# A change to a kernel

A Trainium2 kernel in Tile. Each change is traced through the code before it is run; then its result is given, and at the end why.

## The inputs

From the reference program:

~~~python
kernel_name = 'mk_adaln_d2_jaxref_r8_fb59f9'
~~~

The reference program's inputs, by name, type and shape:

~~~text
L0_attn_x: float32 [32, 256, 128]
L0_attn_w_dk: float32 [128, 128]
L0_attn_b_dk: float32 [128]
L0_attn_w_dv: float32 [128, 128]
L0_attn_b_dv: float32 [128]
L0_attn_w_uk: float32 [128, 128]
L0_attn_b_uk: float32 [128]
L0_attn_w_uv: float32 [128, 128]
L0_attn_b_uv: float32 [128]
L0_attn_w_o: float32 [128, 128]
L0_attn_b_o: float32 [128]
L0_ffn_gate_w: float32 [128, 8]
L0_ffn_w1: float32 [8, 128, 512]
L0_ffn_w2: float32 [8, 512, 128]
L0_ffn_w3: float32 [8, 128, 512]
L0_c: float32 [32, 128]
L0_wmod: float32 [128, 768]
L1_attn_in_proj_w: float32 [512, 128]
L1_attn_out_proj_w: float32 [128, 256]
L1_attn_conv_w_f: float32 [256, 4]
L1_attn_conv_b_f: float32 [256]
L1_attn_x_proj_w_f: float32 [40, 256]
L1_attn_dt_w_f: float32 [256, 8]
L1_attn_dt_b_f: float32 [256]
L1_attn_A_log_f: float32 [256, 16]
L1_attn_D_f: float32 [256]
L1_attn_conv_w_b: float32 [256, 4]
L1_attn_conv_b_b: float32 [256]
L1_attn_x_proj_w_b: float32 [40, 256]
L1_attn_dt_w_b: float32 [256, 8]
L1_attn_dt_b_b: float32 [256]
L1_attn_A_log_b: float32 [256, 16]
L1_attn_D_b: float32 [256]
L1_attn_ln1_g: float32 [128]
L1_attn_ln1_b: float32 [128]
L1_attn_ln_g: float32 [128]
L1_attn_ln_b: float32 [128]
L1_attn_kan_coef: float32 [2, 128, 128, 8]
L1_ffn_gate_w: float32 [128, 8]
L1_ffn_gate_b: float32 [8]
L1_ffn_w1: float32 [8, 128, 512]
L1_ffn_b1: float32 [8, 512]
L1_ffn_w2: float32 [8, 512, 128]
L1_ffn_b2: float32 [8, 128]
L1_c: float32 [32, 128]
L1_wmod: float32 [128, 768]
~~~

## The kernel

This version passes the check below. Parts that the changes do not touch are left out, as marked.

~~~python
import itertools
import math
from contextlib import ExitStack
import numpy as np
import concourse.bacc as bacc
import concourse.bass as bass
import concourse.tile as tile
from concourse import mybir
from concourse.bass_utils import run_bass_kernel_spmd
from concourse.masks import make_identity, make_upper_triangular
F32 = mybir.dt.float32
U32 = mybir.dt.uint32
AF = mybir.ActivationFunctionType
ALU = mybir.AluOpType
AX = mybir.AxisListType
PSUM = bass.MemoryType.PSUM
DRAM = bass.MemoryType.DRAM
P = 128
D = 128
T = 256
H = 16
DH = 8
HP = 32
E = 8
FF = 512
NF = FF // P
CAP = 80
LAST = 16
FIN_X, FIN_G, FIN_S = D, 2 * D, 3 * D
FIN = 3 * D + 1
CHUNKS = 7 * (4,) + (2, 2)
BR = 2 * P
WID = D + 2
WBUF = 3
ROW = 2 * FF + NF * D
DI = 256
NB = DI // P
# ... lines 38 to 44 left out
MOD = 6 * D
SA, CA, GA, SB, CB, GB = range(6)
ROUND = 12582912.0
BIG = 1.0e30
MANUAL = {mybir.EngineType.PE, mybir.EngineType.Activation, mybir.EngineType.DVE, mybir.EngineType.Pool}
TURN = 6.283185
COLS = {}
for _name, _n in (
    ("b_dk", 1), ("b_dv", 1),
# ... lines 54 to 59 left out
def body(ctx: ExitStack, tc: tile.TileContext, a: dict, out: bass.AP):
    nc = tc.nc
    n_b = a["x"].shape[0]
    n_t = n_b * T // P
    n_p = n_b // 2
    def pool(stack, name, bufs=1, space=None):
        return stack.enter_context(tc.tile_pool(name=name, bufs=bufs, **({"space": space} if space else {})))
# ... lines 67 to 69 left out
    ident = const.tile([P, P], F32, tag="ident", name="ident")
    make_identity(nc, ident)
    mhalf = const.tile([P, 4], F32, tag="mhalf", name="mhalf")
# ... lines 73 to 77 left out
    def col(name, i=0, n=1):
        at = COLS[name][0] + i
        return cols[:, at : at + n]
    iota_e = const.tile([P, E], F32, tag="iota_e", name="iota_e")
    nc.gpsimd.iota(iota_e[:], pattern=[[1, E]], base=0, channel_multiplier=0, allow_small_or_imprecise_dtypes=True)
    xs = []
# ... lines 84 to 88 left out
    mods = []
    with ExitStack() as st:
        mp = pool(st, "modp", 2)
        mps = pool(st, "modps", 2, PSUM)
        for layer in range(2):
            wmod = mp.tile([P, MOD], F32, tag="wmod", name="wmod")
            nc.sync.dma_start(wmod[:], a[f"wmod{layer}"])
            cT = mp.tile([P, n_b], F32, tag="cT", name="cT")
            nc.sync.dma_start(cT[:], a[f"cT{layer}"])
            sc = mp.tile([P, n_b], F32, tag="sc", name="sc")
            nc.scalar.activation(sc[:], cT[:], AF.Silu)
            mod = mp.tile([n_b, MOD], F32, tag="mod", name="mod")
            for half in range(2):
                ps = mps.tile([n_b, MOD // 2], F32, tag="ps", name="ps")
                cut = slice(half * MOD // 2, (half + 1) * MOD // 2)
                nc.tensor.matmul(ps[:], sc[:], wmod[:, cut], start=True, stop=True)
                nc.vector.tensor_copy(mod[:, cut], ps[:])
            for which in (CA, CB):
                cut = mod[:, which * D : (which + 1) * D]
                nc.vector.tensor_scalar(cut, cut, 1.0, None, ALU.add)
            for which in (GA, GB):
                cut = mod[:, which * D : (which + 1) * D]
                sign = mp.tile([n_b, D], F32, tag="sign", name="sign")
                nc.vector.tensor_scalar(sign[:], cut, 0.0, 2.0, ALU.is_ge, ALU.mult)
                nc.vector.tensor_scalar(sign[:], sign[:], -1.0, None, ALU.add)
                size = mp.tile([n_b, D], F32, tag="size", name="size")
                nc.scalar.activation(size[:], cut, AF.Abs)
                nc.vector.tensor_scalar(size[:], size[:], 0.25, None, ALU.max)
                nc.vector.tensor_tensor(cut, sign[:], size[:], ALU.mult)
# ... lines 118 to 136 stand in the diff
    def tiles(t, n):
        return t.rearrange("p (b t) d -> p b t d", b=n)
    def transposed(ps, src, n):
        for t in range(n):
            nc.tensor.transpose(ps[:, t * P : (t + 1) * P], src[:, t, :], ident[:])
    names, named = itertools.count(), ""
    def over_e(v, n):
        return v.unsqueeze(2).to_broadcast([P, n, E])
    def restart(prefix):
        nonlocal names, named
        names, named = itertools.count(), prefix
    def wide(pl, n=n_t):
        k = f"{named}w{next(names)}"
        return pl.tile([P, n, E], F32, tag=k, name=k)
    def thin(pl, n=n_t):
        k = f"{named}t{next(names)}"
        return pl.tile([P, n], F32, tag=k, name=k)
    def first_max(pl, v, n=n_t):
        m = thin(pl, n)
        nc.vector.tensor_reduce(m[:], v[:], AX.X, ALU.max)
        eq = wide(pl, n)
        nc.vector.tensor_tensor(eq[:], v[:], over_e(m[:], n), ALU.is_equal)
        at = wide(pl, n)
        nc.vector.tensor_scalar(at[:], eq[:], -float(E), float(E), ALU.mult, ALU.add)
        nc.vector.tensor_tensor(at[:], at[:], iota_e[:].unsqueeze(1).to_broadcast([P, n, E]), ALU.add)
        first = thin(pl, n)
        nc.vector.tensor_reduce(first[:], at[:], AX.X, ALU.min)
        nc.vector.tensor_tensor(eq[:], at[:], over_e(first[:], n), ALU.is_equal)
        return m, eq
    upper = const.tile([P, P], F32, tag="upper", name="upper")
# ... lines 167 to 175 stand in the diff
        nc.vector.tensor_copy(tots[:], ps[:].rearrange("p (t e) -> p e t", e=E))
        cont = pl.tile([P, E, n], F32, tag=f"cont{k}", name=f"cont{k}")
        nc.gpsimd.memset(cont[:], 1.0)
        nc.gpsimd.memset(cont[:, :, 0:1], 0.0)
        so_far = pl.tile([P, E, n], F32, tag=f"sofar{k}", name=f"sofar{k}")
        nc.vector.tensor_tensor_scan(
            so_far[:].rearrange("p e t -> p (e t)"),
            cont[:].rearrange("p e t -> p (e t)"),
            tots[:].rearrange("p e t -> p (e t)"),
            0.0,
            ALU.mult,
# ... lines 187 to 193 stand in the diff
    n_blocks = 2 * n_tok // BR + E - 1
    layer0 = ctx.enter_context(ExitStack())
    rc = pool(layer0, "r_const")
    rh = pool(layer0, "r_h")
    rt = pool(layer0, "r_t")
    rs = pool(layer0, "r_s", 2)
    gate0 = rc.tile([P, E], F32, tag="gate0", name="gate0")
# ... lines 201 to 205 left out
    blank = rc.tile([P, FILL, WID], F32, tag="blank", name="blank")
    nc.gpsimd.memset(blank[:], 0.0)
    nc.gpsimd.memset(blank[:, :, D : D + 1], float(4 * n_tok))
    def blanked(part, parts):
        n = room // P // FILL // parts
        flat = rows_in[0:room, :].rearrange("(p a k) w -> p a (k w)", p=P, k=FILL)
        ins = nc.scalar.dma_start(
            flat[:, part * n : (part + 1) * n, :],
            blank[:].rearrange("p k w -> p (k w)").unsqueeze(1).to_broadcast([P, n, FILL * WID]),
        )
        blanks.append(ins.ins.name)
        if part == 0:
            nc.scalar.dma_start(rows_in[room:, :].rearrange("(p k) w -> p k w", k=2), blank[:, 0:2, :])
    ids = rc.tile([P, n_t], F32, tag="ids", name="ids")
    nc.gpsimd.iota(ids[:], pattern=[[P, n_t]], base=0, channel_multiplier=1, allow_small_or_imprecise_dtypes=True)
    ids2 = rc.tile([P, n_t], F32, tag="ids2", name="ids2")
    nc.gpsimd.tensor_scalar(ids2[:], ids[:], float(n_tok), None, ALU.add)
    filled = rc.tile([P, E], F32, tag="filled", name="filled")
    nc.gpsimd.iota(
        filled[:], pattern=[[n_tok, E]], base=-1, channel_multiplier=0, allow_small_or_imprecise_dtypes=True
    )
# ... lines 227 to 233 stand in the diff
        for b in blanks if group == "in" else ():
            tc.add_manual_dep(ins, b, sync, reason="blank rows first")
        groups[group].append(ins.name)
# ... lines 237 to 243 stand in the diff
        lg = rt.tile([P, n, E], F32, tag=k + "lg", name="lg")
        for i in range(n // 4):
            p = first // 2 + i
            mod = rs.tile([P, 2, 2 * D], F32, tag="mod", name="mod")
# ... lines 248 to 265 stand in the diff
                )
            nc.vector.tensor_copy(lg[:, 4 * i : 4 * i + 4, :].rearrange("p t e -> p (t e)"), ps[:, : 4 * E])
            yield
        restart(k)
        mag = wide(rt, n)
        nc.scalar.activation(mag[:], lg[:], AF.Abs)
        def multiplier(to, m, base):
            far = wide(rt, n)
            nc.vector.tensor_tensor(far[:], mag[:], over_e(m[:], n), ALU.max)
            diff = wide(rt, n)
            nc.vector.tensor_tensor(diff[:], lg[:], over_e(m[:], n), ALU.subtract)
            nc.vector.scalar_tensor_tensor(far[:], far[:], 0.02, diff[:], ALU.mult, ALU.add)
            nc.vector.tensor_scalar(far[:], far[:], 0.0, None, ALU.is_ge)
            ex = wide(rt, n)
            nc.vector.tensor_tensor(ex[:], base[:], over_e(m[:], n), ALU.subtract)
            nc.scalar.activation(ex[:], ex[:], AF.Exp)
            nc.vector.tensor_tensor(ex[:], ex[:], far[:], ALU.mult)
            tot = thin(rt, n)
            nc.vector.tensor_reduce(tot[:], ex[:], AX.X, ALU.add)
            nc.vector.reciprocal(to, tot[:])
        of_t = slice(2 * first, 2 * first + n)
        for to, of in zip(hs, (ids, ids2)):
            nc.gpsimd.tensor_copy(to[:, :, D], of[:, of_t])
        m1, hot1 = first_max(rt, lg, n)
        yield
        multiplier(hs[0][:, :, D + 1], m1, lg)
        yield
        rest = wide(rt, n)
        nc.vector.tensor_scalar(rest[:], hot1[:], -BIG, None, ALU.mult)
        nc.vector.tensor_tensor(rest[:], rest[:], lg[:], ALU.add)
        m2, hot2 = first_max(rt, rest, n)
        yield
        multiplier(hs[1][:, :, D + 1], m2, rest)
# ... lines 299 to 305 stand in the diff
        nc.vector.tensor_tensor(
            at[:], before[:].rearrange("p e t -> p t e"), within.rearrange("p (t e) -> p t e", e=E), ALU.add
        )
        rows_at = []
        for i, hot_i in enumerate((hot1, hot2)):
            nc.vector.tensor_tensor(hot_i[:], hot_i[:], at[:], ALU.mult)
            row = thin(rt, n)
            nc.vector.tensor_reduce(row[:], hot_i[:], AX.X, ALU.add)
            row_u = rt.tile([P, n], U32, tag=f"{k}row{i}", name=f"{k}row{i}")
            nc.vector.tensor_copy(row_u[:], row[:])
            rows_at.append(row_u)
        yield
        for t in range(n):
            for row_u, h in zip(rows_at, hs):
# ... lines 320 to 324 left out
                )
            yield
    with ExitStack() as st:
# ... lines 328 to 496 stand in the diff
                )
# ... lines 498 to 533 stand in the diff
        op = pool(st, "b_op", 4)
        ps_m = pool(st, "b_psm", 2, PSUM)
        ps_h = pool(st, "b_psh", 2, PSUM)
        ps_o = pool(st, "b_pso", 2, PSUM)
# ... lines 538 to 541 left out
            iota_k[:], pattern=[[1, n_blocks]], base=0, channel_multiplier=0, allow_small_or_imprecise_dtypes=True
        )
        empty = bc.tile([P, E], F32, tag="empty", name="empty")
# ... lines 545 to 551 stand in the diff
        nc.vector.tensor_tensor(blocks[:], filled[:], empty[:], ALU.subtract)
        nc.vector.tensor_scalar(blocks[:], blocks[:], 1.0 / BR, 0.5 - 0.5 / BR, ALU.mult, ALU.add)
        nc.vector.tensor_scalar(blocks[:], blocks[:], ROUND, None, ALU.add)
# ... lines 555 to 558 left out
        nc.vector.tensor_tensor(
            past[:],
            iota_k[:].unsqueeze(2).to_broadcast([P, n_blocks, E]),
            upto[:].unsqueeze(1).to_broadcast([P, n_blocks, E]),
            ALU.is_ge,
        )
        of = thin(bc, n_blocks)
        nc.vector.tensor_reduce(of[:], past[:], AX.X, ALU.add)
        nc.vector.tensor_tensor(past[:], past[:], blocks[:].unsqueeze(1).to_broadcast([P, n_blocks, E]), ALU.mult)
        at = thin(bc, n_blocks)
        nc.vector.tensor_reduce(at[:], past[:], AX.X, ALU.add)
        nc.vector.tensor_tensor(at[:], iota_k[:], at[:], ALU.subtract)
        nc.vector.tensor_scalar(at[:], at[:], float(P), None, ALU.mult)
        nc.vector.scalar_tensor_tensor(at[:], of[:], float(n_tok // 2), at[:], ALU.mult, ALU.add)
        nc.vector.tensor_scalar(at[:], at[:], float(room // 2), iota_p[:], ALU.min, ALU.add)
# ... lines 574 to 587 left out
        for j in range(n_blocks):
# ... lines 589 to 610 left out
            hT = bp.tile([P, BR], F32, tag="hT", name="hT")
# ... lines 612 to 625 left out
            for t in range(2):
                for c in range(NF):
                    f = 2 * FF + c * D
                    nc.tensor.matmul(
# ... lines 630 to 634 left out
                        skip_group_check=True,
# ... lines 636 to 656 left out
    rt = pool(ctx, "d_rt")
    def choose(c, bank):
# ... lines 659 to 675 left out
        _, hot = first_max(rt, pr, n)
        flat_hot = hot[:].rearrange("p t e -> p (t e)")
        yield
        ps = bank()
# ... lines 680 to 696 left out
        before = rt.tile([P, n, E], F32, tag="before", name="before")
        nc.vector.tensor_tensor(before[:].rearrange("p t e -> p e t"), upto[:], tots[:], ALU.subtract)
        yield
        ps = bank()
        nc.tensor.matmul(ps[:, :P], flat_hot, upper[:], start=True, stop=False, skip_group_check=True)
        nc.tensor.matmul(
# ... lines 703 to 707 left out
            skip_group_check=True,
# ... lines 709 to 715 left out
    with ExitStack() as st:
        wc = pool(st, "wc")
        sp = pool(st, "c_sp", 2)
# ... lines 719 to 722 left out
        ps_y = pool(st, "c_psy", 1, PSUM)
        ps_m = pool(st, "c_psm", 1, PSUM)
        y_bank = ps_y.tile([P, 2, T], F32, tag="y", name="y")
        m_bank = ps_m.tile([P, 2, T], F32, tag="m", name="m")
        turns = iter(range(10**6))
# ... lines 728 to 765 left out
        for i in range(2 * NB):
# ... lines 767 to 772 left out
            nc.vector.tensor_scalar(skip[:, i, :], ident[:], col("D", i), None, ALU.mult)
        das = []
        for d in range(2):
            das.append([wc.tile([P, 2, 2, T], F32, tag=f"da{d}{i}", name=f"da{d}{i}") for i in range(3)])
# ... lines 777 to 783 left out
        nc.vector.tensor_scalar(turn[:, 0:1], col("ln_g"), 1.0 / (2 * math.pi), None, ALU.mult)
        nc.vector.tensor_scalar(turn[:, 1:2], col("ln_b"), 1.0 / (2 * math.pi), None, ALU.mult)
# ... lines 786 to 788 left out
        def half_bank():
            return m_bank[:, next(turns) % 2, :]
        def vector_of(mod, i):
# ... lines 792 to 817 stand in the diff
            of_two = sp.tile([P, 2, 2, D], F32, tag="of_two", name="of_two", bufs=1)
            for i in range(2):
                of_i = rows_out[i * n_tok + b * T : i * n_tok + (b + 1) * T, :]
                reads("out", nc.sync.dma_start(of_two[:, i], of_i.rearrange("(t p) d -> p t d", p=P)))
            gb = sp.tile([P, D], F32, tag="gb0", name="gb0", bufs=1)
            nc.sync.dma_start(gb[:], mods[0][b, GB * D : (GB + 1) * D].partition_broadcast(P))
            mod = sp.tile([P, 2 * D], F32, tag="mod_a", name="mod_a", bufs=1)
            nc.sync.dma_start(mod[:], mods[1][b, 0 : 2 * D].partition_broadcast(P))
            yield
            nc.gpsimd.tensor_tensor(of_two[:, 0], of_two[:, 0], of_two[:, 1], ALU.add)
            nc.gpsimd.tensor_tensor(of_two[:, 0], of_two[:, 0], vector_of(gb, 0), ALU.mult)
            yield
# ... lines 830 to 841 stand in the diff
            nc.scalar.activation(oT[:], ps[:], AF.Identity, scale=col("ln1_g"), bias=col("ln1_b"))
            yield
            sz = sp.tile([P, NB, T], F32, tag="sz", name="sz", bufs=3)
            for n in range(NB):
                ps = half_bank()
                at = DI + n * P
                nc.tensor.matmul(ps[:], in_w[:, at : at + P], oT[:], start=True, stop=True)
                nc.scalar.copy(sz[:, n, :], ps[:])
            yield
            xc = sp.tile([P, 2, NB, T], F32, tag="xc", name="xc")
            for d in range(2):
                for n in range(NB):
                    ps = half_bank()
                    for c in range(DC - 1, -1, -1):
                        s = DC - 1 - c
                        to = ps[:, s:T] if d == 0 else ps[:, 0 : T - s]
                        of = oT[:, 0 : T - s] if d == 0 else oT[:, s:T]
                        nc.tensor.matmul(
                            to, taps[:, d, n, c, :], of, start=(s == 0), stop=(c == 0), skip_group_check=True
                        )
                    nc.scalar.activation(xc[:, d, n, :], ps[:], AF.Identity, bias=col("conv_b", d * NB + n))
# ... lines 863 to 867 left out
            for d in range(2):
                for i in range(2):
                    ps = half_bank()
                    for n in range(NB):
                        nc.tensor.matmul(
# ... lines 873 to 877 left out
                            skip_group_check=True,
# ... lines 879 to 882 left out
            for d in range(2):
                ps = half_bank()
                for n in range(NB):
                    nc.tensor.matmul(
# ... lines 887 to 891 left out
                        skip_group_check=True,
# ... lines 893 to 910 left out
            ready[b] = h, sz, xc, dt, u, bc
        FRONT = 25
        def back(b, h, ys):
            x = row_of(b)
            mod = sp.tile([P, 4 * D], F32, tag="mod_b", name="mod_b")
            nc.sync.dma_start(mod[:], mods[1][b, GA * D : (GB + 1) * D].partition_broadcast(P))
            ps = half_bank()
            for t in range(2):
                for i in range(2 * NB):
                    nc.tensor.matmul(
# ... lines 921 to 925 left out
                        skip_group_check=True,
                    )
# ... lines 928 to 934 stand in the diff
            nc.scalar.activation(w[:], ps[:], AF.Identity, scale=turn[:, 0:1], bias=turn[:, 1:2])
            yield
# ... lines 937 to 939 left out
            for cut in halves:
# ... lines 941 to 943 left out
                nc.scalar.activation(m[:, cut], r[:, cut], AF.Identity, bias=rounds[:, 0:1])
                nc.scalar.activation(m[:, cut], m[:, cut], AF.Identity, bias=rounds[:, 1:2])
                yield
                nc.gpsimd.tensor_tensor(r[:, cut], r[:, cut], m[:, cut], ALU.subtract)
# ... lines 948 to 950 left out
            for cut in halves:
                nc.scalar.activation(r[:, cut], r[:, cut], AF.Sin, scale=TURN)
                nc.scalar.activation(m[:, cut], m[:, cut], AF.Sin, scale=-TURN, bias=halfpi[:])
            yield
            for k in range(0, GRID, 2):
                ps = half_bank()
                for t in range(2):
                    for i in (k, k + 1):
                        for j, of in enumerate((m, r)):
                            nc.tensor.matmul(
                                ps[:, t * D : (t + 1) * D],
                                of[:, i, t * P : (t + 1) * P],
# ... lines 963 to 965 left out
                                skip_group_check=True,
# ... lines 967 to 969 left out
            nc.gpsimd.tensor_tensor(h[:], h[:], vector_of(mod, 0), ALU.mult)
            nc.gpsimd.tensor_tensor(x, x, h[:], ALU.add)
            to = slice(b * T, (b + 1) * T)
            fin = fin_d[to, :].rearrange("(t p) w -> p t w", p=P)
            ins = nc.sync.dma_start(out_rows[to, :].rearrange("(t p) d -> p t d", p=P), x)
            stored.append(ins.ins.name)
            nc.sync.dma_start(fin[:, :, FIN_X : FIN_X + D], x)
# ... lines 977 to 983 stand in the diff
            yield
            ps = half_bank()
            transposed(ps, h2, 2)
            h2T = one.tile([P, T], F32, tag="h2T", name="h2T")
            nc.scalar.copy(h2T[:], ps[:])
            yield
            ps = half_bank()
# ... lines 991 to 994 left out
            at = 2 * b % (2 * LAST)
            nc.vector.tensor_copy(lg[:, at : at + 2, :].rearrange("p t e -> p (t e)"), ps[:, : 2 * E])
            done = 2 * (b + 1)
            if done % LAST == 0 and done < n_t:
                yield
                yield from choose(done // LAST - 1, half_bank)
        UNITS = 2 * NB * 2 * 2
        PER_Y = UNITS // (2 * NB)
        n_u = n_b * UNITS
        class Unit:
            def __init__(self, k):
# ... lines 1006 to 1008 left out
                qs, rows = divmod(i % PER_Y, 2)
# ... lines 1010 to 1017 left out
        def spread_out(k_a, k_u):
            work = []
# ... lines 1020 to 1027 left out
            for i in range(4):
                for of in work:
                    to, lhs, rhs = of[i]
# ... lines 1031 to 1044 left out
        def scanned(k):
            e = live[k]
            step = 1 if e.d == 0 else -1
            e.hs = big.tile([P, 4, T], F32, tag="hs", name="hs")
# ... lines 1049 to 1060 left out
        def gathered(k):
            pair = [live.pop(k), live.pop(k + 1)]
            e = pair[0]
            y = sums[k // PER_Y] = y_bank[:, k // PER_Y % 2, :]
            if k % PER_Y == 0:
                nc.tensor.matmul(
# ... lines 1067 to 1071 left out
                    skip_group_check=True,
                )
            for i in range(4):
                for of in pair:
                    j, r, p, q = of.groups[i]
                    nc.tensor.matmul(
# ... lines 1078 to 1082 left out
                        skip_group_check=True,
                    )
        gated = {}
        streams = []
        def gate_y(i):
            b, at = divmod(i, 2 * NB)
# ... lines 1089 to 1094 left out
        with tc.manual_schedule(engines=MANUAL):
# ... lines 1096 to 1116 left out
    with ExitStack() as st:
        wd = pool(st, "wd")
        sp = pool(st, "d_sp", 4)
        ps_m = pool(st, "d_psm", 3, PSUM)
# ... lines 1121 to 1132 left out
        def a_bank():
            return ps_m.tile([P, 512], F32, tag="m", name="m")
        for _ in choose(n_t // LAST - 1, a_bank):
# ... lines 1136 to 1140 left out
        at = wd.tile([P, E], F32, tag="at", name="at")
# ... lines 1142 to 1157 left out
        for half in range(4):
# ... lines 1159 to 1174 left out
        for e in range(E):
            of = fin[:CAP, e, :]
# ... lines 1177 to 1204 left out
            for name in stored:
                tc.add_manual_dep(ins, name, sync, reason="behind the residual's rows")
def laid_out(v):
# ... lines 1208 to 1223 left out
    inv = (np.float32(1.0) / np.float32(10000.0) ** (np.arange(0, DH, 2, dtype=np.float32) / np.float32(DH))).astype(
# ... lines 1225 to 1297 left out
~~~

## The check

Each version is built for the chip and then run in the instruction-level simulator with its race detector on. The run must end, and the outputs must be finite and agree with the reference within bounds. A version can fail by a data race, a semaphore race, a deadlock, NaN or inf, wrong values, a read of memory that it has not written, or a refusal by the build. The simulator fills memory that was never written with NaN and refuses most reads of bytes that still belong to an earlier tile. Tile gives a tile its slot at its first write; tiles of one tag take their slots in the order in which the code first writes them, while other ready work may be reordered; a deadlock over slots is found when the kernel is built.

## Change 1, to the kernel above

~~~diff
--- before.py
+++ after.py
@@ -118,19 +118,6 @@
             mod_d = scratch.tile([n_b, MOD], F32, tag=f"mod{layer}", name=f"mod{layer}")
             nc.sync.dma_start(mod_d[:], mod[:])
             mods.append(mod_d)
-    def norm(sp, to, src, eps, n=4):
-        st6 = sp.tile([P, n, 6], F32, tag="st6", name="st6")
-        mv = sp.tile([P, n, 2], F32, tag="mv", name="mv")
-        for t in range(n):
-            nc.vector.bn_stats(st6[:, t, :], src[:, t, :])
-            nc.vector.bn_aggr(mv[:, t, :], st6[:, t, :])
-        rstd = sp.tile([P, n], F32, tag="rstd", name="rstd")
-        nc.vector.tensor_scalar(rstd[:], mv[:, :, 1], eps, None, ALU.add)
-        nc.gpsimd.tensor_tensor(rstd[:], rstd[:], mhalf[:, :n], ALU.pow)
-        for t in range(n):
-            nc.vector.tensor_scalar(
-                to[:, t, :], src[:, t, :], mv[:, t, 0:1], rstd[:, t : t + 1], ALU.subtract, ALU.mult
-            )
     def per_row(mod, which, n):
         v = mod[:, :, which * D : (which + 1) * D]
         return v.unsqueeze(2).to_broadcast([P, n, 2, D])
@@ -167,9 +154,9 @@
     make_upper_triangular(nc, upper[:])
     ones = const.tile([P, P], F32, tag="ones", name="ones")
     nc.gpsimd.memset(ones[:], 1.0)
-    def running(pl, ps_m, hot, n):
+    def running(pl, bank, hot, n):
         flat_hot = hot[:].rearrange("p t e -> p (t e)")
-        ps = ps_m.tile([P, 512], F32, tag="m", name="m")[:, : n * E]
+        ps = bank()[:, : n * E]
         nc.tensor.matmul(ps[:], ones[:], flat_hot, start=True, stop=True)
         k = f"{named}{next(names)}"
         tots = pl.tile([P, E, n], F32, tag=f"tots{k}", name=f"tots{k}")
@@ -187,7 +174,7 @@
             ALU.add,
         )
         nc.vector.tensor_tensor(tots[:], so_far[:], tots[:], ALU.subtract)
-        ps = ps_m.tile([P, 512], F32, tag="m", name="m")[:, : n * E]
+        ps = bank()[:, : n * E]
         nc.tensor.matmul(ps[:], upper[:], flat_hot, start=True, stop=True)
         return tots, so_far, ps
     n_tok = n_b * T
@@ -227,7 +214,9 @@
     groups = {"in": [], "out": []}
     sync = mybir.DependencyInfo(mybir.DependencyClass.Sync, mybir.DependencyReason.DATA)
     blanks = []
+    spacer = rc.tile([P, 1], F32, tag="spacer", name="spacer")
     def scattered(group, **args):
+        nc.gpsimd.memset(spacer[:], 0.0)
         ins = nc.gpsimd.indirect_dma_start(in_offset=None, **args).ins
         tc.declare_no_dep(ins, group=group, reason="rows of their own")
         tc.add_to_no_dep_group(group, ins)
@@ -237,7 +226,28 @@
     def reads(group, ins):
         for name in groups[group]:
             tc.add_manual_dep(ins.ins, name, sync, reason="scattered rows")
-    def routed(first, n_rows, ps_m):
+    def normed(sp, to, src, eps, n=2):
+        st6 = sp.tile([P, n, 6], F32, tag=f"st6_{n}", name="st6", bufs=3)
+        mv = sp.tile([P, n, 2], F32, tag=f"mv_{n}", name="mv", bufs=3)
+        for t in range(n):
+            nc.vector.bn_stats(st6[:, t, :], src[:, t, :])
+        for t in range(n):
+            nc.vector.bn_aggr(mv[:, t, :], st6[:, t, :])
+        yield
+        rstd = sp.tile([P, n], F32, tag=f"rstd_{n}", name="rstd", bufs=3)
+        off = sp.tile([P, n], F32, tag=f"off_{n}", name="off", bufs=3)
+        nc.gpsimd.tensor_scalar(rstd[:], mv[:, :, 1], eps, None, ALU.add)
+        nc.gpsimd.tensor_tensor(rstd[:], rstd[:], mhalf[:, :n], ALU.pow)
+        nc.gpsimd.tensor_tensor(off[:], mv[:, :, 0], rstd[:], ALU.mult)
+        nc.gpsimd.tensor_scalar(off[:], off[:], -1.0, None, ALU.mult)
+        yield
+        for t in range(n):
+            nc.scalar.activation(
+                to[:, t, :], src[:, t, :], AF.Identity, scale=rstd[:, t : t + 1], bias=off[:, t : t + 1]
+            )
+            if t % 2 == 1:
+                yield
+    def routed(first, n_rows, bank):
         n = 2 * n_rows
         k = f"{n}_"
         hs = [rh.tile([P, n, WID], F32, tag=f"h{i}_{n}", name=f"h{i}_{n}") for i in range(2)]
@@ -248,18 +258,18 @@
             for j in range(2):
                 nc.sync.dma_start(mod[:, j, :], mods[0][2 * p + j, SB * D : (CB + 1) * D].partition_broadcast(P))
             h = hs[0][:, 4 * i : 4 * i + 4, 0:D]
-            norm(rs, h, xs[p], 1e-5)
-            yield
+            yield from normed(rs, h, xs[p], 1e-5, 4)
             nc.gpsimd.tensor_tensor(tiles(h, 2), tiles(h, 2), per_row(mod, CB - SB, 2), ALU.mult)
             nc.gpsimd.tensor_tensor(tiles(h, 2), tiles(h, 2), per_row(mod, 0, 2), ALU.add)
             yield
-            ps = ps_m.tile([P, 512], F32, tag="m", name="m")
-            transposed(ps, h, 4)
             hT = rs.tile([P, 512], F32, tag="hT", name="hT")
-            nc.scalar.copy(hT[:], ps[:])
-            nc.scalar.copy(hs[1][:, 4 * i : 4 * i + 4, 0:D], h)
-            yield
-            ps = ps_m.tile([P, 512], F32, tag="m", name="m")
+            for j in range(2):
+                ps = bank()
+                transposed(ps, h[:, 2 * j : 2 * j + 2, :], 2)
+                nc.scalar.copy(hT[:, j * T : (j + 1) * T], ps)
+                nc.scalar.copy(hs[1][:, 4 * i + 2 * j : 4 * i + 2 * j + 2, 0:D], h[:, 2 * j : 2 * j + 2, :])
+                yield
+            ps = bank()
             for t in range(4):
                 nc.tensor.matmul(
                     ps[:, t * E : (t + 1) * E], hT[:, t * P : (t + 1) * P], gate0[:], start=True, stop=True
@@ -299,7 +309,7 @@
         yield
         hot = wide(rt, n)
         nc.vector.tensor_tensor(hot[:], hot1[:], hot2[:], ALU.add)
-        before, so_far, within = running(rt, ps_m, hot, n)
+        before, so_far, within = running(rt, bank, hot, n)
         nc.vector.tensor_tensor(before[:], before[:], filled[:].unsqueeze(2).to_broadcast([P, E, n]), ALU.add)
         nc.vector.tensor_tensor(filled[:], filled[:], so_far[:, :, n - 1], ALU.add)
         at = wide(rt, n)
@@ -328,169 +338,194 @@
         wa = pool(st, "wa")
         pads = pool(st, "pads")
         sp = pool(st, "a_sp", 2)
-        ap1 = pool(st, "a_1", 1)
-        pp = pool(st, "a_p", 3)
-        ps_s = pool(st, "a_pss", 3, PSUM)
-        ps_m = pool(st, "a_psm", 2, PSUM)
-        wdk, wdv, wuk, wuv, wo = (wa.tile([P, D], F32, tag=n, name=n) for n in ("wdk", "wdv", "wuk", "wuv", "wo"))
-        for t, n in ((wdk, "w_dk"), (wdv, "w_dv"), (wuk, "w_uk"), (wuv, "w_uv"), (wo, "w_o")):
+        ps_e = pool(st, "a_pse", 1, PSUM)
+        ps_x = pool(st, "a_psx", 2, PSUM)
+        ps_y = pool(st, "a_psy", 1, PSUM)
+        ps_m = pool(st, "a_psm", 1, PSUM)
+        o_bank = ps_y.tile([P, 2, T], F32, tag="o", name="o")
+        m_bank = ps_m.tile([P, 2, T], F32, tag="m", name="m")
+        turns = itertools.count()
+        def half_bank():
+            return m_bank[:, next(turns) % 2, :]
+        wuk, wuv, wo = (wa.tile([P, D], F32, tag=n, name=n) for n in ("wuk", "wuv", "wo"))
+        downs = [wa.tile([P, D], F32, tag=n, name=n) for n in ("wdk", "wdv")]
+        for t, n in (*zip(downs, ("w_dk", "w_dv")), (wuk, "w_uk"), (wuv, "w_uv"), (wo, "w_o")):
             nc.sync.dma_start(t[:], a[n])
         rows = wa.tile([P, 3, D], F32, tag="rows", name="rows")
         nc.sync.dma_start(rows[:].rearrange("p a d -> p (a d)"), a["rows"].partition_broadcast(P))
-        cosT = wa.tile([P, 4, DH], F32, tag="cosT", name="cosT")
-        sinT = wa.tile([P, 4, DH], F32, tag="sinT", name="sinT")
-        nc.sync.dma_start(cosT[:], a["cos"])
-        nc.sync.dma_start(sinT[:], a["sin"])
-        padded = []
-        for i in range(2):
-            three = [pads.tile([P, 4, H, HP], F32, tag=f"{n}{i}", name=f"{n}{i}") for n in ("q", "k", "v")]
-            for t in three:
+        cosT = wa.tile([P, 2, DH], F32, tag="cosT", name="cosT")
+        sinT = wa.tile([P, 2, DH], F32, tag="sinT", name="sinT")
+        nc.sync.dma_start(cosT[:], a["cos"][:, 0:2])
+        nc.sync.dma_start(sinT[:], a["sin"][:, 0:2])
+        w_kv = wa.tile([P, 2, D], F32, tag="w_kv", name="w_kv")
+        for i, (down, up, bias) in enumerate(((downs[0], wuk, "b_dk"), (downs[1], wuv, "b_dv"))):
+            ps = half_bank()
+            nc.tensor.transpose(ps[:, :P], down[:], ident[:])
+            downT = wa.tile([P, P], F32, tag=f"downT{i}", name=f"downT{i}")
+            nc.vector.tensor_copy(downT[:], ps[:, :P])
+            ps = half_bank()
+            nc.tensor.matmul(ps[:, :D], downT[:], up[:], start=True, stop=True)
+            nc.vector.tensor_copy(w_kv[:, i, :], ps[:, :D])
+            ps = half_bank()
+            nc.tensor.matmul(ps[:, :D], col(bias).to_broadcast([P, P]), up[:], start=True, stop=True)
+            nc.vector.tensor_tensor(rows[:, i, :], rows[:, i, :], ps[:, :D], ALU.add)
+        padded = {}
+        for n, bufs in (("q", 4), ("k", 2), ("v", 4)):
+            padded[n] = [pads.tile([P, 2, H, HP], F32, tag=f"{n}{i}", name=f"{n}{i}") for i in range(bufs)]
+            for t in padded[n]:
                 nc.gpsimd.memset(t[:], 0.0)
-            for t in three[1:]:
-                nc.gpsimd.memset(t[:, :, :, DH : DH + 1], 1.0)
-            padded.append(three)
-        cosB = cosT[:].unsqueeze(2).to_broadcast([P, 4, H, DH])
+                if n != "q":
+                    nc.gpsimd.memset(t[:, :, :, DH : DH + 1], 1.0)
+        def pad(n, b):
+            return padded[n][b % len(padded[n])]
+        cosB = cosT[:].unsqueeze(2).to_broadcast([P, 2, H, DH])
         half = DH // 2
         def rope(to, src):
-            turned = ap1.tile([P, 4, H, DH], F32, tag="turned", name="turned")
+            turned = sp.tile([P, 2, H, DH], F32, tag="turned", name="turned")
             nc.gpsimd.tensor_tensor(to[:, :, :, 0:DH], src, cosB, ALU.mult)
             for lo, of in ((0, half), (half, 0)):
                 nc.gpsimd.tensor_tensor(
                     turned[:, :, :, lo : lo + half],
                     src[:, :, :, of : of + half],
-                    sinT[:, :, lo : lo + half].unsqueeze(2).to_broadcast([P, 4, H, half]),
+                    sinT[:, :, lo : lo + half].unsqueeze(2).to_broadcast([P, 2, H, half]),
                     ALU.mult,
                 )
             nc.gpsimd.tensor_tensor(to[:, :, :, 0:DH], to[:, :, :, 0:DH], turned[:], ALU.add)
-        def heads_transposed(to, pad, bb):
-            ps = ps_s.tile([P, 2, 2 * T], F32, tag="s", name="s")
+        def row_of(b):
+            return xs[b // 2][:, 2 * (b % 2) : 2 * (b % 2) + 2, :]
+        mod_of, kTs, qTs, qmTs = {}, {}, {}, {}
+        def prepared(b):
+            q_pad, k_pad, v_pad = (pad(n, b) for n in "qkv")
+            mod = mod_of[b] = sp.tile([P, 3 * D], F32, tag="mod", name="mod", bufs=5)
+            nc.sync.dma_start(mod[:], mods[0][b, 0 : 3 * D].partition_broadcast(P))
+            h = sp.tile([P, 2, D], F32, tag="h", name="h", bufs=3)
+            yield from normed(sp, h, row_of(b), 1e-5)
+            ca, sa = (mod[:, i * D : (i + 1) * D].unsqueeze(1).to_broadcast([P, 2, D]) for i in (CA, SA))
+            nc.gpsimd.tensor_tensor(h[:], h[:], ca, ALU.mult)
+            nc.gpsimd.tensor_tensor(h[:], h[:], sa, ALU.add)
+            nc.gpsimd.memset(q_pad[:, :, :, DH : DH + 1], 0.0)
+            yield
+            rope(q_pad, h[:].rearrange("p t (h d) -> p t h d", d=DH))
+            ps = half_bank()
+            transposed(ps, h, 2)
+            hT = sp.tile([P, T], F32, tag="hT", name="hT")
+            nc.scalar.copy(hT[:], ps)
+            yield
+            kk = sp.tile([P, 2, D], F32, tag="kk", name="kk")
+            for t in range(2):
+                ps = half_bank()
+                nc.tensor.matmul(
+                    ps,
+                    hT[:, t * P : (t + 1) * P],
+                    w_kv[:].rearrange("p i d -> p (i d)"),
+                    start=True,
+                    stop=True,
+                )
+                nc.vector.tensor_tensor(kk[:, t, :], ps[:, 0:D], rows[:, 0, :], ALU.add)
+                nc.vector.tensor_tensor(
+                    v_pad[:, t, :, 0:DH],
+                    ps[:, D:].rearrange("p (h d) -> p h d", d=DH),
+                    rows[:, 1, :].rearrange("p (h d) -> p h d", d=DH),
+                    ALU.add,
+                )
+                yield
+            rope(k_pad, kk[:].rearrange("p t (h d) -> p t h d", d=DH))
+        PREPARED = 8
+        def heads_transposed(to, of, g):
+            ps = half_bank()
+            for t in range(2):
+                src = of[:, t, 4 * g : 4 * g + 4, :]
+                nc.tensor.transpose(ps[:, t * P : (t + 1) * P], src.rearrange("p h d -> p (h d)"), ident[:])
+            nc.scalar.copy(to[:, g, :], ps)
+        def turned(b):
+            kT = kTs[b] = sp.tile([P, 4, T], F32, tag="kT", name="kT", bufs=3)
+            qT = qTs[b] = sp.tile([P, 4, T], F32, tag="qT", name="qT")
             for g in range(4):
-                for t in range(2):
-                    src = pad[:, 2 * bb + t, 4 * g : 4 * g + 4, :]
-                    at = (g % 2) * T + t * P
-                    nc.tensor.transpose(ps[:, g // 2, at : at + P], src.rearrange("p h d -> p (h d)"), ident[:])
-            nc.scalar.copy(to[:].rearrange("p g t -> p (g t)"), ps[:].rearrange("p i t -> p (i t)"))
-        def prepared(p):
-            q_pad, k_pad, v_pad = padded[p % 2]
-            mod = sp.tile([P, 2, 3 * D], F32, tag="mod", name="mod")
-            for i in range(2):
-                nc.sync.dma_start(mod[:, i, :], mods[0][2 * p + i, 0 : 3 * D].partition_broadcast(P))
-            h = sp.tile([P, 4, D], F32, tag="h", name="h")
-            norm(sp, h, xs[p], 1e-5)
-            nc.gpsimd.tensor_tensor(tiles(h, 2), tiles(h, 2), per_row(mod, CA, 2), ALU.mult)
-            nc.gpsimd.tensor_tensor(tiles(h, 2), tiles(h, 2), per_row(mod, SA, 2), ALU.add)
-            yield
-            ps = ps_m.tile([P, 512], F32, tag="m", name="m")
-            transposed(ps, h, 4)
-            hT = sp.tile([P, 512], F32, tag="hT", name="hT")
-            nc.scalar.copy(hT[:], ps[:])
-            nc.gpsimd.memset(q_pad[:, :, :, DH : DH + 1], 0.0)
-            rope(q_pad, h[:].rearrange("p t (h d) -> p t h d", d=DH))
-            yield
-            for wd, wu, bias, row, which in ((wdk, wuk, "b_dk", 0, "k"), (wdv, wuv, "b_dv", 1, "v")):
-                ps = ps_m.tile([P, 512], F32, tag="m", name="m")
-                nc.tensor.matmul(ps[:], wd[:], hT[:], start=True, stop=True)
-                cT = sp.tile([P, 512], F32, tag="ckvT", name="ckvT")
-                nc.scalar.activation(cT[:], ps[:], AF.Identity, bias=col(bias))
+                heads_transposed(kT, pad("k", b), g)
                 yield
-                ps = ps_m.tile([P, 512], F32, tag="m", name="m")
-                for t in range(4):
-                    nc.tensor.matmul(
-                        ps[:, t * D : (t + 1) * D], cT[:, t * P : (t + 1) * P], wu[:], start=True, stop=True
-                    )
-                up = ps[:].rearrange("p (t d) -> p t d", t=4)
-                over = rows[:, row, :].unsqueeze(1).to_broadcast([P, 4, D])
-                if which == "k":
-                    kk = ap1.tile([P, 4, D], F32, tag="kk", name="kk")
-                    nc.vector.tensor_tensor(kk[:], up, over, ALU.add)
-                    rope(k_pad, kk[:].rearrange("p t (h d) -> p t h d", d=DH))
-                else:
-                    nc.vector.tensor_tensor(
-                        v_pad[:, :, :, 0:DH],
-                        up.rearrange("p t (h d) -> p t h d", d=DH),
-                        over.rearrange("p t (h d) -> p t h d", d=DH),
-                        ALU.add,
-                    )
+                heads_transposed(qT, pad("q", b), g)
                 yield
-            ready[2 * p] = ready[2 * p + 1] = mod
-        def unit(jp, g, keys, queries):
-            sc = ps_s.tile([P, 2, 2, T], F32, tag="s", name="s")
+        UNITS_A = 8
+        n_s = n_b * UNITS_A
+        exs = {}
+        def unit(to, k, stationary, moving):
+            g, jp = divmod(k % UNITS_A, 2)
             for t in range(2):
                 for i in range(2):
                     r = slice(HP * (2 * jp + i), HP * (2 * jp + i + 1))
+                    yield to[:, i, t, :], stationary[r, g, t * P : (t + 1) * P], moving[r, g, :]
+        def scores(k_e, k_m):
+            work = []
+            if 0 <= k_e < n_s:
+                b = k_e // UNITS_A
+                e = exs[k_e] = ps_e.tile([P, 2, 2, T], F32, tag="e", name="e")
+                work.append(unit(e, k_e, kTs[b], qmTs[b]))
+            found = None
+            if 0 <= k_m < n_s:
+                b = k_m // UNITS_A
+                found = ps_x.tile([P, 2, 2, T], F32, tag="x", name="x")
+                work.append(unit(found, k_m, qTs[b], kTs[b]))
+            for pair in zip(*work):
+                for to, lhs, rhs in pair:
+                    nc.tensor.matmul(to, lhs, rhs, start=True, stop=True)
+            if 0 <= k_e < n_s:
+                ex = sp.tile([P, 2, 2, T], F32, tag="ex", name="ex", bufs=4)
+                nc.scalar.activation(ex[:], exs[k_e][:], AF.Exp, scale=1.0 / math.sqrt(DH))
+                exs[k_e] = ex
+            if found is not None:
+                b, i = divmod(k_m, UNITS_A)
+                nc.vector.tensor_reduce(
+                    pad("q", b)[:, :, 2 * i : 2 * i + 2, DH].rearrange("p t h -> p h t"),
+                    found[:],
+                    AX.X,
+                    ALU.max,
+                    negate=True,
+                )
+        oTs = {}
+        def weighted(k):
+            b, i = divmod(k, UNITS_A)
+            g = i // 2
+            if g == 0:
+                oTs[b] = sp.tile([P, 4, T], F32, tag="oT", name="oT")
+            pair = exs.pop(k), exs.pop(k + 1)
+            o = o_bank[:, k // 2 % 2, :]
+            for t in range(2):
+                for j in range(4):
                     nc.tensor.matmul(
-                        sc[:, i, t, :], keys[r, g, t * P : (t + 1) * P], queries[r, g, :], start=True, stop=True
+                        o[HP * j : HP * (j + 1), :],
+                        pad("v", b)[:, t, 4 * g + j, :],
+                        pair[j // 2][:, j % 2, t, :],
+                        start=(t == 0),
+                        stop=(t == 1),
+                        skip_group_check=True,
                     )
-            return sc
-        def maxima(b):
-            bb = b % 2
-            q_pad, k_pad, _ = padded[b // 2 % 2]
-            kT = sp.tile([P, 4, T], F32, tag="kT", name="kT")
-            heads_transposed(kT, k_pad, bb)
-            qT = sp.tile([P, 4, T], F32, tag="qT", name="qT")
-            heads_transposed(qT, q_pad, bb)
-            yield
-            for g in range(4):
-                for jp in range(2):
-                    sc = unit(jp, g, qT, kT)
-                    at = 4 * g + 2 * jp
-                    nc.vector.tensor_reduce(
-                        q_pad[:, 2 * bb : 2 * bb + 2, at : at + 2, DH].rearrange("p t h -> p h t"),
-                        sc[:],
-                        AX.X,
-                        ALU.max,
-                        negate=True,
+            nc.scalar.copy(oTs[b][:, g, :], o)
+        def finished(b):
+            oT = oTs.pop(b)
+            ao = sp.tile([P, 2, D], F32, tag="ao", name="ao")
+            for t in range(2):
+                for gg in range(2):
+                    ps = half_bank()
+                    for g in range(2):
+                        nc.tensor.transpose(
+                            ps[:, g * P : (g + 1) * P], oT[:, 2 * gg + g, t * P : (t + 1) * P], ident[:]
+                        )
+                    by_head = ps.rearrange("p (h d) -> p h d", d=HP)
+                    inv = sp.tile([P, H // 2], F32, tag="inv", name="inv")
+                    nc.vector.reciprocal(inv[:], by_head[:, :, DH])
+                    nc.vector.tensor_tensor(
+                        ao[:, t, gg * D // 2 : (gg + 1) * D // 2].rearrange("p (h d) -> p h d", d=DH),
+                        by_head[:, :, 0:DH],
+                        inv[:].unsqueeze(2).to_broadcast([P, H // 2, DH]),
+                        ALU.mult,
                     )
                     yield
-            qmT = sp.tile([P, 4, T], F32, tag="qmT", name="qmT")
-            heads_transposed(qmT, q_pad, bb)
-            scored[b] = kT, qmT
-            yield
-        def attended(b):
-            p, bb = divmod(b, 2)
-            kT, qmT = scored.pop(b)
-            v_pad = padded[p % 2][2]
-            x = xs[p][:, 2 * bb : 2 * bb + 2, :]
-            oT = sp.tile([P, 4, T], F32, tag="oT", name="oT")
-            for g in range(4):
-                exs = []
-                for jp in range(2):
-                    sc = unit(jp, g, kT, qmT)
-                    ex = pp.tile([P, 2, 2, T], F32, tag="ex", name="ex")
-                    nc.scalar.activation(ex[:], sc[:], AF.Exp, scale=1.0 / math.sqrt(DH))
-                    exs.append(ex)
-                    yield
-                av = ps_m.tile([P, 512], F32, tag="m", name="m")
-                for t in range(2):
-                    for j in range(4):
-                        nc.tensor.matmul(
-                            av[HP * j : HP * (j + 1), 0:T],
-                            v_pad[:, 2 * bb + t, 4 * g + j, :],
-                            exs[j // 2][:, j % 2, t, :],
-                            start=(t == 0),
-                            stop=(t == 1),
-                        )
-                nc.scalar.copy(oT[:, g, :], av[:, 0:T])
-            ao = sp.tile([P, 2, D], F32, tag="ao", name="ao")
-            for t in range(2):
-                ps = ps_m.tile([P, 512], F32, tag="m", name="m")
-                for g in range(4):
-                    nc.tensor.transpose(ps[:, g * P : (g + 1) * P], oT[:, g, t * P : (t + 1) * P], ident[:])
-                by_head = ps[:].rearrange("p (h d) -> p h d", d=HP)
-                inv = sp.tile([P, H], F32, tag="inv", name="inv")
-                nc.vector.reciprocal(inv[:], by_head[:, :, DH])
-                nc.vector.tensor_tensor(
-                    ao[:, t, :].rearrange("p (h d) -> p h d", d=DH),
-                    by_head[:, :, 0:DH],
-                    inv[:].unsqueeze(2).to_broadcast([P, H, DH]),
-                    ALU.mult,
-                )
-            yield
-            ps = ps_m.tile([P, 512], F32, tag="m", name="m")
+            ps = half_bank()
             transposed(ps, ao, 2)
             aoT = sp.tile([P, T], F32, tag="aoT", name="aoT")
-            nc.scalar.copy(aoT[:], ps[:, :T])
-            ps = ps_m.tile([P, 512], F32, tag="m", name="m")
+            nc.scalar.copy(aoT[:], ps)
+            yield
+            ps = half_bank()
             for t in range(2):
                 nc.tensor.matmul(
                     ps[:, t * D : (t + 1) * D], aoT[:, t * P : (t + 1) * P], wo[:], start=True, stop=True
@@ -498,36 +533,46 @@
             y = sp.tile([P, 2, D], F32, tag="y", name="y")
             nc.vector.tensor_tensor(
                 y[:],
-                ps[:, : 2 * D].rearrange("p (t d) -> p t d", t=2),
+                ps.rearrange("p (t d) -> p t d", t=2),
                 rows[:, 2, :].unsqueeze(1).to_broadcast([P, 2, D]),
                 ALU.add,
             )
-            ga = ready[b][:, bb, GA * D : (GA + 1) * D].unsqueeze(1).to_broadcast([P, 2, D])
+            yield
+            ga = mod_of.pop(b)[:, GA * D : (GA + 1) * D].unsqueeze(1).to_broadcast([P, 2, D])
             nc.gpsimd.tensor_tensor(y[:], y[:], ga, ALU.mult)
+            x = row_of(b)
             nc.gpsimd.tensor_tensor(x, x, y[:], ALU.add)
-        ready, scored = {}, {}
-        behind = []
-        def together(*work):
-            work = [w for w in work if w is not None]
-            while work:
-                work = [w for w in work if next(w, work) is not work]
+        starts = list(itertools.accumulate(CHUNKS, initial=0))
+        streams, behind = [], []
+        with tc.manual_schedule(engines=MANUAL):
+            for s in range(-2 * UNITS_A - PREPARED, n_s + 3 * UNITS_A):
+                b, i = divmod(s, UNITS_A)
+                scores(s + 1, s + UNITS_A)
+                if s % 2 == 1 and 0 <= s - 1 < n_s:
+                    weighted(s - 1)
+                m = s + UNITS_A - 2
+                if s % 2 == 0 and 0 <= m < n_s:
+                    b_m, g = m // UNITS_A, m % UNITS_A // 2
+                    if g == 0:
+                        qmTs[b_m] = sp.tile([P, 4, T], F32, tag="qmT", name="qmT")
+                    heads_transposed(qmTs[b_m], pad("q", b_m), g)
+                b_p, i_p = divmod(s + 2 * UNITS_A + PREPARED, UNITS_A)
+                if i_p == 0 and b_p < n_b:
+                    streams.append(prepared(b_p))
+                if i == 0 and 0 <= b + 2 < n_b:
+                    streams.append(turned(b + 2))
+                if i == 1 and 0 <= b - 1 < n_b:
+                    streams.append(finished(b - 1))
+                if i == 2 and b - 2 in range(4):
+                    blanked(b - 2, 4)
+                if i == 2 and b - 1 in starts[1:-1]:
+                    c = starts.index(b - 1) - 1
+                    behind.append(routed(starts[c], CHUNKS[c], half_bank))
+                streams[:] = [w for w in streams if next(w, w) is not w]
                 if behind and next(behind[0], behind) is behind:
                     behind.pop(0)
-        together(prepared(0))
-        ahead = None
-        together(maxima(0))
-        starts = list(itertools.accumulate(CHUNKS, initial=0))
-        for b in range(n_b):
-            if b in starts[1:]:
-                behind.append(routed(b - CHUNKS[starts.index(b) - 1], CHUNKS[starts.index(b) - 1], ps_m))
-            if b in range(1, 5):
-                blanked(b - 1, 4)
-            p, bb = divmod(b, 2)
-            if bb == 0:
-                ahead = prepared(p + 1) if p + 1 < n_p else None
-            together(attended(b), maxima(b + 1) if b + 1 < n_b else None, ahead if bb == 0 else None)
-        while behind:
-            together(behind.pop(0))
+                if s > n_s + UNITS_A + 1 and not streams and not behind:
+                    break
     with ExitStack() as st:
         bc = pool(st, "b_c")
         bp = pool(st, "b_bp", 3)
@@ -545,7 +590,7 @@
         nc.gpsimd.iota(
             empty[:], pattern=[[n_tok, E]], base=-1, channel_multiplier=0, allow_small_or_imprecise_dtypes=True
         )
-        for _ in routed(starts[-2], CHUNKS[-1], ps_m):
+        for _ in routed(starts[-2], CHUNKS[-1], lambda: ps_m.tile([P, 512], F32, tag="m", name="m")[:, :T]):
             pass
         restart("k")
         blocks = thin(bc, E)
@@ -792,26 +837,6 @@
             return mod[:, i * D : (i + 1) * D].unsqueeze(1).to_broadcast([P, 2, D])
         def row_of(b):
             return xs[b // 2][:, 2 * (b % 2) : 2 * (b % 2) + 2, :]
-        def normed(to, src, eps):
-            st6 = sp.tile([P, 2, 6], F32, tag="st6", name="st6", bufs=3)
-            mv = sp.tile([P, 2, 2], F32, tag="mv", name="mv", bufs=4)
-            for t in range(2):
-                nc.vector.bn_stats(st6[:, t, :], src[:, t, :])
-            for t in range(2):
-                nc.vector.bn_aggr(mv[:, t, :], st6[:, t, :])
-            yield
-            rstd = sp.tile([P, 2], F32, tag="rstd", name="rstd", bufs=4)
-            off = sp.tile([P, 2], F32, tag="off", name="off", bufs=4)
-            nc.gpsimd.tensor_scalar(rstd[:], mv[:, :, 1], eps, None, ALU.add)
-            nc.gpsimd.tensor_tensor(rstd[:], rstd[:], mhalf[:, :2], ALU.pow)
-            nc.gpsimd.tensor_tensor(off[:], mv[:, :, 0], rstd[:], ALU.mult)
-            nc.gpsimd.tensor_scalar(off[:], off[:], -1.0, None, ALU.mult)
-            yield
-            for t in range(2):
-                nc.scalar.activation(
-                    to[:, t, :], src[:, t, :], AF.Identity, scale=rstd[:, t : t + 1], bias=off[:, t : t + 1]
-                )
-            yield
         ready = {}
         def front(b):
             x = row_of(b)
@@ -830,12 +855,12 @@
             nc.gpsimd.tensor_tensor(x, x, of_two[:, 0], ALU.add)
             yield
             h = sp.tile([P, 2, D], F32, tag="h", name="h", bufs=4)
-            yield from normed(h, x, 1e-5)
+            yield from normed(sp, h, x, 1e-5)
             nc.gpsimd.tensor_tensor(h[:], h[:], vector_of(mod, CA), ALU.mult)
             nc.gpsimd.tensor_tensor(h[:], h[:], vector_of(mod, SA), ALU.add)
             yield
             o = one.tile([P, 2, D], F32, tag="o", name="o")
-            yield from normed(o, h, 1e-12)
+            yield from normed(sp, o, h, 1e-12)
             ps = half_bank()
             transposed(ps, o, 2)
             oT = one.tile([P, T], F32, tag="oT", name="oT")
@@ -928,7 +953,7 @@
             om = one.tile([P, 2, D], F32, tag="om", name="om")
             nc.scalar.copy(om[:].rearrange("p t d -> p (t d)"), ps[:])
             yield
-            yield from normed(om, om, 1e-12)
+            yield from normed(sp, om, om, 1e-12)
             ps = half_bank()
             transposed(ps, om, 2)
             w = one.tile([P, T], F32, tag="w", name="w")
@@ -977,7 +1002,7 @@
             nc.sync.dma_start(fin[:, :, FIN_G : FIN_G + D], vector_of(mod, GB - GA))
             yield
             h2 = one.tile([P, 2, D], F32, tag="h2", name="h2")
-            yield from normed(h2, x, 1e-5)
+            yield from normed(sp, h2, x, 1e-5)
             nc.gpsimd.tensor_tensor(h2[:], h2[:], vector_of(mod, CB - GA), ALU.mult)
             nc.gpsimd.tensor_tensor(h2[:], h2[:], vector_of(mod, SB - GA), ALU.add)
             nc.sync.dma_start(fin[:, :, 0:D], h2[:])
~~~

### Trace

1. The hunks, in order.
   - The first removes `norm`.
   - `running` and `routed` take `bank`, a callable, instead of the pool `ps_m`.
   - `scattered` gains a Pool memset of `spacer` [P,1].
   - A shared `normed(sp, to, src, eps, n=2)` appears, with tags `st6_n`, `mv_n`, `rstd_n` and `off_n`, 3 bufs each.
   - `routed` normalises through `normed(..., 4)` and transposes in two halves.
   - The attention section is rewritten. Its PSUM is `e` (1 buf), `x` (2), `o_bank` and `m_bank`. It has 4 q, 2 k and 4 v pads, and folds the weights into `w_kv`. One loop over `s` runs under `manual_schedule`.
   - The last `routed` call passes a lambda.
   - The local `normed` goes, and its callers pass `sp`.

2. PSUM space. `e` is [P,2,2,256] F32, 4 KiB, so 2 banks. `x` is 2 bufs of 2 banks, so 4. `o` and `m` take 1 each. The sum is 8, exactly the eight banks per partition.

3. Do different row tiles write one bank together? `unit` writes `to[:, i, t, :]` from rows `HP * (2 * jp + i)`, and index `i` selects a whole bank. `e` takes k = s+1 and `found` takes k = s+8. Their parities differ, so the four row groups go to four different banks. The next `e` uses the other `jp` in the same slot, but the Exp that reads `e`, and so its matmuls, come before that slot is given again. Closed by the `i` index and the single-buffer release.

4. `o_bank` flags. For each `t` and `j` the output is partitions 32j to 32j+31, with `start=(t == 0)`. The Trainium skill's PSUM page makes the zero region one bank times the quadrants written, so `j` groups do not clear each other. The other half is already complete, and clearing bits leaves its data. Between t=0 and t=1 of one `j`, no other start touches that quadrant. Closed.

5. Row sequence, row 0. `prepared(0)` starts at s=-24 and needs 3+1+1+2 = 7 yields, so 8 nexts, ending at s=-17. `turned(0)` starts at -16; its last q transpose is at -9. Maxima k_m=0 are at s=-8. `qmT` g=0 is at s=-6, after k_m 0 and 1 (s=-8, -7). `scores` k_e=0 is at s=-1, and k_e=6 (g=3) at s=5, after `qmT` g=3 at s=0. Every operand is written before it is read.

6. Slots for row b.
   - `mod` is first written at 8b-24 and last read in the seventh next of `finished(b)`, at 8b+9+6 = 8b+15. The fifth successor arrives at 8b+16, so 5 bufs suffice.
   - `kT` runs from 8b-16 to 8b+6; the third successor is written at 8b+8.
   - `qmT` runs from 8b-6 to 8b+6; the second successor is at 8b+10.
   - `ex` has at most 3 live of 4.
   - v pad b is last read at 8b+7, and `prepared(b+4)` writes it at about 8b+13.
   
   No slot waits on a later instruction.

7. `m_bank` halves. Each `half_bank()` in `prepared`, `turned`, `finished` and `routed` is filled and evacuated before the next yield. `running` takes two halves, reads the first into `tots`, and `within` is read in the same segment. A half is therefore not retaken before its reader is traced.

8. Does the loop run every started `routed` to its end? CHUNKS sums to 32, so n_b = 32 and n_s = 256. `range(-2 * UNITS_A - PREPARED, n_s + 3 * UNITS_A)` is s = -24 to 279. `starts` is 0, 4, ..., 28, 30, 32. The trigger `i == 2 and b - 1 in starts[1:-1]` gives s = 42 for chunk 0, then every 32 steps: chunk 6 at b=29, s=234. Chunk 7 (rows 28, 29) is at b=31, s=250.

9. Nexts per chunk, n=8. For each `i`, `normed` with n=4 yields 4 times (stats, offsets, t=1, t=3). One more follows the modulation, two the transposes and one the logits, so 8. Two trips give 16. After that come yields behind `first_max`, `multiplier`, the second `first_max`, the second `multiplier`, and `rows_at`: 5, so 21. The scatter loop yields once per `t` (the `yield` sits at the inner `for`'s indent): 8, so 29. The chunk ends at its 30th next.

10. One next per step: `if behind and next(behind[0], behind) is behind`. Chunk 0 occupies s=42..71, before the next at 74. Chunk 6 occupies 234..263. Chunk 7 waits in `behind` and gets its first next at 264.

11. Chunk 7, n=4: 8 + 5 + 4 = 17 yields, 18 nexts, so s=264..281. The loop's last step is 279, which is the 16th next. Yield 13 is the one after `rows_at`. Next 14 scatters t=0, next 15 t=1, next 16 t=2. The t=3 scatters need next 17, at s=280, which is never run. Does the `break` or a later drain cover it? The break only shortens the loop, and the removed `while behind: together(behind.pop(0))` has no successor. The next section calls only `routed(starts[-2], ...)`, a fresh generator for rows 30 and 31. The finding stands.

12. Consequence. Both expert rows for the 128 tokens of row 29's second half never reach `rows_in`, although `filled` has already counted them. Their places hold blank rows whose id is `float(4 * n_tok)`, beyond the ids 0..2·n_tok-1 in use. The lines that scatter to `rows_out` are left out. With no row bearing those ids, nothing printed writes their `rows_out` rows. `front(29)` then loads them with `of_two[:, i]` and adds them into `x`. Memory never written holds NaN. Any initial fill of `rows_out` is not among the printed lines; with one, the values would be finite and wrong.

13. Remaining places. `transposed(ps, h[:, 2*j:2*j+2, :], 2)` indexes two tiles of 128 columns, which fit 256. `ps[:, : 4 * E]` is 32 columns and `n * E` at most 64, which fit. The Pool ops in `normed` touch SBUF only. The 3 bufs in the later section depend on stream overlap in lines left out. The unfinished generator leaves no wait behind it, so the build is not stalled by it.

14. Weighing: slots, banks and order in the attention loop hold. The missing two nexts are fixed by the trace-time count and occur on every schedule. The first visible sign should be NaN from unwritten `rows_out` rows; finite wrong values, or a refused read of those rows, come behind that.

Verdict before the run: it produces NaN or inf (chance of passing: 7 in 100).

### Result

The version produced NaN or inf.

~~~text
NonfiniteError: rows_out_200 has 16384 nan elements, 50%
~~~

## Trying a fix

Steps 8 to 12 found it: `routed` for rows 28 and 29 needs s=281, but the loop ends at 279. The unscattered t=3 tile is 128 tokens by `D`, 16384 elements, exactly 50% of row 29's [256, 128] read from `rows_out`, named `rows_out_200` in the message.

~~~diff
--- before.py
+++ after.py
@@ -546,5 +546,5 @@
         streams, behind = [], []
         with tc.manual_schedule(engines=MANUAL):
-            for s in range(-2 * UNITS_A - PREPARED, n_s + 3 * UNITS_A):
+            for s in range(-2 * UNITS_A - PREPARED, n_s + 4 * UNITS_A):
                 b, i = divmod(s, UNITS_A)
                 scores(s + 1, s + UNITS_A)
~~~

The range now reaches s=287, so nexts 17 and 18 run at 280 and 281; the second pops the generator and the `break` fires. The guards keep the added steps from starting other work, and no tile or bank is added. The remaining risk is a fault the NaN hid: rows 29 to 31 in the later sections, or a race reported only at the end. That risk looks small. Chance of passing: 86 in 100.

The patched version passed the check.

The pass confirms that the two missing nexts were the fault; the patched version was not run on a chip. The patch cures it: the t=3 scatters are now issued at s=280, and 281 only ends the generator. No order is added, and nothing of the change is given up. The larger bound is still a constant that does not follow `CHUNKS`: six spare steps remain. No other printed place needs mending.

## Why change 1 failed

The deciding rule comes from the code: a generator left unfinished emits no further instructions. The earlier kernel was protected by `while behind: together(behind.pop(0))`, which drained whatever the main loop had not advanced. A chip would be harmed too, since the scatters are absent from the program (not run).

The trace in hindsight. The forecast was right, by the true cause. Step 11 decided it, on the counts of steps 8 to 10, and these hold on a recount.

Step 12 left open whether `rows_out` gets an initial fill in the left-out lines; the NaN shows that the missing rows had none, and the share of one load fits the single missing half-row. Step 13 left the later section's 3 bufs to unprinted lines; the patched version keeps them and passes the check. The runs showed no second fault.

To carry over. When work is moved into generators advanced once per step of a bounded loop and the final drain is removed, count each generator's nexts, queueing included, against the loop's last step.
